# A change to a kernel

A Trainium2 kernel in raw Bass. Each change is traced through the code before it is run; then its result is given, and at the end why.

## The inputs

From the reference program:

~~~python
kernel_name = 'mk_prb_d1_jaxref_r4_92c536'
~~~

The reference program's inputs, by name, type and shape:

~~~text
L0_attn_x: float32 [4, 1024, 256]
L0_attn_W_qkv: float32 [256, 768]
L0_attn_b_qkv: float32 [768]
L0_attn_W_out: float32 [256, 256]
L0_attn_b_out: float32 [256]
L0_ffn_w_gate: float32 [16, 256]
L0_ffn_w1_e: float32 [16, 128, 256]
L0_ffn_w3_e: float32 [16, 128, 256]
L0_ffn_w2_e: float32 [16, 256, 128]
L0_ffn_w1_s: float32 [256, 256]
L0_ffn_w3_s: float32 [256, 256]
L0_ffn_w2_s: float32 [256, 256]
~~~

## The kernel

This version passes the check below. Parts that the changes do not touch are left out, as marked.

~~~python
from contextlib import ExitStack
import numpy as np
import concourse.bass as bass
from concourse import mybir
F32 = mybir.dt.float32
BF16 = mybir.dt.bfloat16
I32, U32 = mybir.dt.int32, mybir.dt.uint32
ALU = mybir.AluOpType
ACT = mybir.ActivationFunctionType
AX = mybir.AxisListType
P = 128
B, T, C = 4, 1024, 256
N = B * T
H, D = 16, 16
NT = N // P
TPB = T // P
CC = C // P
E, F = 16, 128
# ... lines 19 to 24 stand in the diff
NG = B * H // HG
GR = HG * D
QH = T // 2
# ... lines 28 to 34 left out
def need(eng, sem, n):
    if isinstance(n, int) and n <= 0:
        return
    eng.wait_ge(sem, n)
def wait_alone(eng, sem, n, passed):
    eng.wait_ge(sem, n)
    eng.sem_inc(passed, 1)
class Chain:
    def __init__(self, eng, sem, passed=None):
        self.eng, self.sem, self.passed, self.base, self.n = eng, sem, passed, 0, 0
    def link(self, ins):
        self.n += 1
        ins.then_inc(self.sem, 1)
        self.follow(self.passed)
# ... lines 49 to 52 left out
    def follow(self, passed):
        if passed is None:
            self.eng.wait_ge(self.sem, self.base + self.n)
        else:
            wait_alone(self.eng, self.sem, self.base + self.n, passed)
# ... lines 58 to 61 left out
def steps(eng, n, per, total, work):
    deepest = max(lag for lag, _ in work)
    def round_(j, count=per):
        for s in range(count):
            for lag, part in work:
                k = j * per + s - lag
                if isinstance(k, int) and not 0 <= k < total:
                    continue
                part(k, (s - lag) % per, j + (s - lag) // per)
    round_(0)
# ... lines 72 to 78 stand in the diff
        ps = lambda n, s: ctx.enter_context(nc.psum_tensor(n, s, F32))
        sem = lambda n: ctx.enter_context(nc.semaphore(n))
        xs = sb("xs", [P, NT, C])
# ... lines 82 to 88 left out
        ident = keep["ident"]
# ... lines 90 to 95 left out
        xn = sb("xn_a", [P, 4, C])
        xt = sb("xt_a", [P, 2, CC, P])
        qks = sb("qks", [P, 2, 2 * C])
        rc = sb("rc", [P, 2, 2 * C])
        rs = sb("rs", [P, 2, 2 * C])
        qr = sb("qr", [P, 2, 2 * C])
        r1 = sb("r1", [P, 2, 4, P])
# ... lines 103 to 108 stand in the diff
            rank=[P, TPB, G], ok=[P, TPB, G], ms=[P, TPB, E], top=[P, TPB, 8], a=[P, TPB, PAD + E], bq=[P, TPB, PAD + E],
            c=[P, TPB, PAD + E], ex2=[P, TPB, PAD + E], cnt=[P, TPB], ws=[P, TPB],
            kth=[P, TOPK], mw=[P, TPB, TOPK, E]).items()}
        pT = [ps(f"pT{i}", [P, 512]) for i in range(2)]
# ... lines 113 to 121 left out
        xn_ok, xT_ok, xt_ok = sem("xn_ok"), sem("xT_ok"), sem("xt_ok")
# ... lines 123 to 125 left out
        st_out = [sem(f"st_out{i}") for i in range(2)]
        v_out = [sem(f"v_out{i}") for i in range(2)]
# ... lines 128 to 133 stand in the diff
        TURN, PROJ, ROT, BACK, SPLIT = 2, 3, 4, 6, 7
        @block.sync
        def _(sp):
            sp.dma_start(brow[:, 0:3 * C], b_qkv.rearrange("(a c) -> a c", a=1)).then_inc(b_in, 16)
            sp.dma_start(xs[:, 0:TPB, :], x_tiles[0]).then_inc(x_in[0], 16)
            sp.dma_start(wsb[:], w_qkvg.rearrange("(c p) n -> p c n", p=P)).then_inc(w_in, 16)
            for b in range(1, B):
                sp.dma_start(xs[:, b * TPB:(b + 1) * TPB, :], x_tiles[b]).then_inc(x_in[b], 16)
            sp.dma_start(ropesb[:], rope.rearrange("(n p) a d -> p n a d", p=P)).then_inc(c_in, 16)
# ... lines 143 to 145 left out
            def store_xn(k, t, b):
                sp.wait_ge(xn_ok, k + 1)
                sp.dma_start(s_xn[bass.ds(k * P, P), :], xn[:, t % 4, :]).then_inc(xn_out[t % 4], 16)
            def store_v(k, t, b):
                sp.wait_ge(vs_ok, k + 1)
                sp.dma_start(s_v[bass.ds(k * P, P), :, :], vst[:, t % 2, :, :]).then_inc(v_out[t % 2], 16)
            def store_parts(k, t, b):
# ... lines 153 to 161 left out
                for part in range(3):
                    for blk in range(4):
# ... lines 164 to 166 left out
                        else:
                            dst = s_k[bass.ds(b, 1), part, :, heads, hh * QH:(hh + 1) * QH]
                        sp.dma_start(dst.rearrange("b d h t -> (b h) d t"), stg[:, hh, part, blk, :])\
                            .then_inc(st_out[hh], 16)
            steps(sp, B, TPB, NT, [(0, store_xn), (PROJ, store_v), (SPLIT, store_parts)])
            for i in range(2):
                sp.wait_ge(v_out[i], 16 * NT // 2)
            load_values(sp, s_v, first["vt"], 0, 0, first["v_in"])
            for i in range(2):
# ... lines 176 to 181 stand in the diff
            own.link(nc.gpsimd.memset(ident[:], 0.0))
            nc.gpsimd.affine_select(out=ident[:], in_=ident[:], compare_op=ALU.not_equal, fill=1.0, base=0,
                                    pattern=[[-1, P]], channel_multiplier=1).then_inc(id_ok, 1)
            nc.gpsimd.memset(ones3[:], 1.0).then_inc(ones_ok, 1)
            nc.gpsimd.memset(vst[:], 1.0).then_inc(ones_ok, 1)
            nc.gpsimd.memset(keep["ones"][:], 1.0).then_inc(mats_ok, 1)
            below = keep["below"]
# ... lines 189 to 194 stand in the diff
            pool.wait_ge(c_in, 16)
            def sines(k, t, b):
                sl = t % 2
                pool.wait_ge(qks_ok, k + 1)
                need(pool, qr_ok, k - 1)
                src = qks[:, sl, :].rearrange("p (h d) -> p h d", d=D)
                dst = rs[:, sl, :].rearrange("p (h d) -> p h d", d=D)
# ... lines 202 to 205 left out
                nc.gpsimd.tensor_tensor(dst[:, :, hd:D], src[:, :, 0:hd],
                                        sn[:, :, hd:D].to_broadcast([P, 2 * H, hd]), ALU.mult).then_inc(rs_ok, 1)
                nc.gpsimd.tensor_tensor(rc[:, sl, :].rearrange("p (h d) -> p h d", d=D), src,
                                        ropesb[:, t, 0:1, :].to_broadcast([P, 2 * H, D]), ALU.mult).then_inc(rc_ok, 1)
            def part3(k, t, b):
                sl, hh, c0 = t % 2, t // 4, (t % 4) * P
# ... lines 212 to 216 left out
        def _(dve):
            own = Chain(dve, dve_own)
            v = nc.vector
            v.memset(brow[:, 3 * C:W], 0.0).then_inc(b0_ok, 1)
# ... lines 221 to 227 left out
            def spread(t0, t1):
                for t in range(t0, t1):
                    last = v.bn_aggr(mv[:, t, :], bnst[:, t, :])
# ... lines 231 to 241 left out
            for t in range(TPB):
                last = v.bn_stats(bnst[:, t, :], xs[:, t, :])
# ... lines 244 to 255 left out
            def other_stats(k, t, b):
                if not isinstance(k, int):
                    return
                if t < 6:
                    for n in range(TPB + 4 * t, TPB + 4 * t + 4):
                        dve.wait_ge(x_in[n // TPB], 16)
                        last = v.bn_stats(bnst[:, n, :], xs[:, n, :])
                    if t == 5:
                        last.then_inc(stats_ok, 1)
                if t == 6:
                    dve.wait_ge(stats_ok, 1)
                    for n in range(TPB, NT):
                        last = v.bn_aggr(mv[:, n, :], bnst[:, n, :])
                    last.then_inc(stats_ok, 1)
# ... lines 270 to 305 left out
        def _(act):
# ... lines 307 to 314 left out
            def root(k, t, b):
# ... lines 316 to 321 stand in the diff
                nc.scalar.activation(xt[:, t % 2, :, :], pT[t % 2][:, 0:C].rearrange("p (c n) -> p c n", c=CC),
                                     ACT.Copy).then_inc(xt_ok, 1)
# ... lines 324 to 353 left out
        def _(pe):
            pe.wait_ge(id_ok, 1)
            pe.wait_ge(ones_ok, 1)
            pe.wait_ge(w_in, 16)
            pe.wait_ge(b3_in, 48)
            def turn(k, t, b):
                pe.wait_ge(xn_ok, k + 1)
                need(pe, xt_ok, k - 1)
                for c in range(CC):
                    mm = pe.transpose(pT[t % 2][:, c * P:(c + 1) * P], xn[:, t % 4, c * P:(c + 1) * P], ident[:])
                mm.then_inc(xT_ok, 1)
            def project(k, t, b):
                pe.wait_ge(xt_ok, k + 1)
                need(pe, qks_ok, k - 1)
                pe.matmul(pQ[t % 2][:, :], ones3[:], bias3[:, 0:2 * C], start=True, stop=False)
                for c in range(CC):
                    mm = pe.matmul(pQ[t % 2][:, :], xt[:, t % 2, c, :], wsb[:, c, 0:2 * C],
                                   start=False, stop=(c == CC - 1))
                mm.then_inc(qk_ok, 1)
                need(pe, lg_ok, k - 1)
                pe.matmul(pV[t % 2][:, 0:C + E], ones3[:], bias3[:, 2 * C:W], start=True, stop=False)
                for c in range(CC):
                    mm = pe.matmul(pV[t % 2][:, 0:C + E], xt[:, t % 2, c, :], wsb[:, c, 2 * C:W],
                                   start=False, stop=(c == CC - 1))
                mm.then_inc(vg_ok, 1)
            def back(k, t, b):
                pe.wait_ge(qr_ok, k + 1)
                need(pe, r1_ok, k - 1)
                for blk in range(4):
                    mm = pe.transpose(pR[t % 2][:, blk * P:(blk + 1) * P], qr[:, t % 2, blk * P:(blk + 1) * P],
                                      ident[:])
                mm.then_inc(qrT_ok, 1)
            steps(pe, B, TPB, NT, [(BACK, back), (TURN, turn), (PROJ, project)])
ROOT_LINKS, ROUTE_LINKS = 5, 42
PAD = 8
def route(nc, dve, own, gb, keep, b, piece, ex_ok, ex_used, sel_ok, passed):
# ... lines 390 to 393 left out
    rows = bass.ds(b * TPB, TPB)
# ... lines 395 to 417 left out
    if piece == 3:
# ... lines 419 to 423 left out
        for t in range(TPB):
            last = v.max(gb["top"][:, t, :], gb["ms"][:, t, :])
# ... lines 426 to 432 left out
    if piece == 5:
# ... lines 434 to 437 left out
        v.tensor_copy(keep["sel"][:, rows, :], gb["a"][:, :, PAD:]).then_inc(sel_ok, 1)
# ... lines 439 to 457 left out
QUADS = 16
# ... lines 459 to 463 left out
def halve(nc, own, a, width):
# ... lines 465 to 476 stand in the diff
    g.tensor_copy(plan["filled"][:], plan["ifull"][:]).then_inc(counters_ok, 1)
def plan_counts(nc, own, plan, keep, counters_ok, nt_ok):
    full = [P, E, NT]
    own.eng.wait_ge(counters_ok, 1)
    own.link(nc.vector.tensor_tensor(plan["full"][:], keep["tot"][:].unsqueeze(2).to_broadcast(full),
                                     plan["filled"][:].unsqueeze(1).to_broadcast(full), ALU.is_gt))
    nc.vector.tensor_reduce(plan["nt"][:], plan["full"][:], AX.X, ALU.add).then_inc(nt_ok, 1)
def plan_offsets(nc, own, plan, nt_ok, sums_ok):
    g = nc.gpsimd
    wait_alone(own.eng, nt_ok, 1, own.passed)
# ... lines 487 to 500 left out
    own.link(g.tensor_copy(keep["where"][:].rearrange("p (n k) -> p n k", k=TOPK), plan["prod"][:, :, :, 0]))
def plan_tiles(nc, own, plan, sums_ok, eid_ok):
# ... lines 503 to 507 left out
    nc.vector.tensor_scalar(plan["eidc"][:], plan["eidf"][:], float(E - 1), None, ALU.min).then_inc(eid_ok, 1)
Q_RUNS = [(0, 1, 3), (1, 1, 2), (2, 1, 1)]
K_RUNS = [(0, 3, 1), (0, 2, 1), (0, 1, 1)]
def load_operands(eng, s_q, s_k, qt, kt, gi, done):
    for src, dst, runs in ((s_q[0], qt[:, 0, :, :], Q_RUNS), (s_q[1], qt[:, 1, :, :], Q_RUNS), (s_k, kt, K_RUNS)):
        row = 0
        for part, count, rep in runs:
            heads = bass.ds(gi % 4 * HG, HG)
            parts = src[bass.ds(gi // 4, 1), part:part + count, :, heads, :].rearrange("b a d h t -> (b a) d (h t)")
            if rep > 1:
                parts = parts.to_broadcast([rep, D, parts.shape[2]])
            end = row + count * rep * D
            eng.dma_start(dst[row:end], parts).then_inc(done, 16)
            row = end
# ... lines 522 to 528 stand in the diff
        qt = [first["qt"], sb("qt1", [P, 2, HG, QH], BF16)]
        kt = [first["kt"], sb("kt1", [P, HG, T], BF16)]
        vt = [first["vt"], sb("vt1", [P, KC, HG * VW])]
# ... lines 532 to 538 left out
        on = sb("on", [P, 2, 4, HG, D])
        identb = sb("identb", [P, P], BF16)
        ident = keep["ident"]
# ... lines 542 to 545 left out
        qk_in = [first["qk_in"], sem("qk_in1")]
        v_in = [first["v_in"], sem("v_in1")]
# ... lines 548 to 551 left out
        mrow_in = [sem(f"mrow_in{i}") for i in range(2)]
        osb_ok, rec_ok = sem("osb_ok"), sem("rec_ok")
# ... lines 554 to 569 stand in the diff
            more = {2: ["out"], 10: ["out"], ROWS1: ["rows"], ROWS0: ["rows"]}.get(k, [])
            return tasks + more
        FIRST = AHEAD + 1
        FIRST_ROWS = 18
        before = [sum(len(uses(i)) for i in range(k)) for k in range(QUADS + 1)]
        PER = before[QUADS]
        def place(g, k, i):
            return FIRST + g * PER + before[k] + i
        @block.sync
        def _(sp):
            def load(buf, gi):
                load_operands(sp, s_q, s_k, qt[buf], kt[buf], gi, qk_in[buf])
            def load_v(buf, j, gg):
                load_values(sp, s_v, vt[buf], j, gg, v_in[buf])
            def rows(use, half, buf):
                sp.wait_ge(mx_free, use + 1)
                sp.dma_start(qt[buf][KR:KR + MR, half, :, :], mrow[:, half, :]).then_inc(mrow_in[half], 16)
            def store(use, half, j, gg):
                sp.wait_ge(mx_free, use + 1)
                dst = s_o[bass.ds((j // 2) * T + half * QH, QH), bass.ds((j % 2) * 2 * GR + gg * GR, GR)]
                sp.dma_start(dst.rearrange("(n p) c -> p n c", p=P),
                             on[:, half, :, :, :].rearrange("p n h d -> p n (h d)")).then_inc(o_out[half], 16)
# ... lines 592 to 611 left out
            def weights(g):
                w_in = keep["w_in"]
                if g == 0:
                    sp.wait_ge(eid_ok, 1)
                    for n in range(2):
                        sp.dma_start(keep["eid"][0:1, n * P:(n + 1) * P], plan["eidc"][:, n:n + 1])\
                            .then_inc(eid_in, 16)
                    sp.dma_start(keep["w13"][:], w13.rearrange("(c p) e n -> p c e n", p=P)).then_inc(w_in, 16)
                    return
                sp.dma_start(keep["w2"][:], w2).then_inc(w_in, 16)
                sp.dma_start(keep["w_out"][:], w_out.rearrange("(c p) n -> p c n", p=P)).then_inc(w_in, 16)
                sp.dma_start(keep["b_out"][:], b_out.rearrange("(a c) -> a c", a=1).to_broadcast([P, C]))\
                    .then_inc(w_in, 16)
# ... lines 625 to 631 stand in the diff
            sp.wait_ge(mrow_in[0], 16 * (NG + 1))
            sp.wait_ge(eid_in, 32)
        @block.gpsimd
        def _(pool):
            own = Chain(pool, pool_own, passed)
            own.link(nc.gpsimd.memset(identb[:], 0.0))
            nc.gpsimd.affine_select(out=identb[:], in_=identb[:], compare_op=ALU.not_equal, fill=1.0, base=0,
                                    pattern=[[-1, P]], channel_multiplier=1).then_inc(id_ok, 1)
            wait_alone(pool, id_ok, 1, passed)
            nc.gpsimd.memset(kt[1][KR:KR + MR, :, :], 1.0).then_inc(row1_ok, 1)
# ... lines 642 to 648 stand in the diff
                own.link(nc.gpsimd.tensor_scalar(mp[:, half, 0, :], mx[:, half, :], -1.0, 0.0, ALU.mult, ALU.add))
                own.link(nc.gpsimd.tensor_tensor(mrest[:], mx[:, half, :], mp[:, half, 0, :], ALU.add))
# ... lines 651 to 653 left out
            def send(n, sl, uses):
                if not (isinstance(uses, int) and uses == 0):
# ... lines 656 to 667 stand in the diff
                for gg in range(2):
                    g = j * 2 + gg
                    for half in (1, 0):
                        i = gg * 2 + 1 - half
                        split(2 * g + 2 - half, half, place(g, SWITCH - 1 if half else SWITCH + 7, 1))
                        if not isinstance(j, int):
                            send(4 * j + i, i % 2, 2 * j + i // 2)
# ... lines 675 to 683 stand in the diff
            for i in range(2):
                wait_alone(pool, plan_out[i], 64 * NT // 2, passed)
        @block.scalar
        def _(act):
            def body(j):
                for gg in range(2):
                    g = j * 2 + gg
                    for k in range(QUADS):
                        q = g * QUADS + k
                        need(act, pv_ok, q - 1)
                        for i in range(4):
                            act.wait_ge(st_ok, q * 4 + i + 1)
                            nc.scalar.activation(pr[:, (k % 2) * 4 + i, :], pst[i % 2][:, :], ACT.Exp, scale=SCALE)\
                                .then_inc(exp_ok, 1)
                            if k % 8 == 1 and i == 1:
                                u = 2 * g + k // 8 - 1
                                if not (isinstance(u, int) and u < 0):
                                    take_o(u, (k // 8 + 1) % 2)
            def take_o(u, half):
                act.wait_ge(pv_ok, 8 * (u + 1))
                nc.scalar.activation(osb[:, :], po[half][:, :], ACT.Copy).then_inc(osb_ok, 1)
            act.wait_ge(pre_ok, 1)
            nc.scalar.activation(keep["tot"][:], pst[1][:, 0:E], ACT.Copy).then_inc(keep_ok, 1)
            act.wait_ge(pre_ok, 2)
            nc.scalar.activation(keep["pre"][:].rearrange("p n e -> p (n e)"), po[1][:, :], ACT.Copy)\
                .then_inc(keep_ok, 1)
            act.wait_ge(po_ok, 1)
            rounds(act, NG // 2, body)
            take_o(2 * NG - 1, 1)
        @block.vector
        def _(dve):
# ... lines 715 to 719 left out
            def maxrows(use, slot, half, sent):
                dve.wait_ge(mx_full, use + 1)
                need(dve, mrow_in[half], 16 * sent)
                nc.vector.tensor_copy(mrow[:, half, :], pm[slot][0:48, 0, 0:P]).then_inc(mx_free, 1)
            def normalise(use, slot, half, u, outs):
                dve.wait_ge(mx_full, use + 1)
                o = pm[slot][:, 0, :].rearrange("p (m w) -> p m w", w=32)
                nc.vector.reciprocal(rec[:].unsqueeze(2), o[:, :, D:VW]).then_inc(rec_ok, 1)
                dve.wait_ge(rec_ok, u + 1)
                need(dve, o_out[half], outs * 16)
                nc.vector.tensor_tensor(on[:, half, :, :, :].rearrange("p n h d -> p (n h) d"), o[:, :, 0:D],
                                        rec[:].unsqueeze(2).to_broadcast([P, 16, D]), ALU.mult).then_inc(mx_free, 1)
            planned = Chain(dve, plan_dve)
# ... lines 733 to 741 left out
            def body(j):
                for gg in range(2):
                    g = j * 2 + gg
                    for k in range(QUADS):
# ... lines 746 to 749 left out
                        for i, what in enumerate(uses(k)):
                            use = place(g, k, i)
                            slot = (FIRST + before[k] + i) % 2
# ... lines 753 to 768 left out
        def _(pe):
# ... lines 770 to 827 left out
            def body(j):
                for gg in range(2):
                    g = j * 2 + gg
                    for k in range(QUADS):
# ... lines 832 to 844 left out
                        slots = [(FIRST + before[k] + i) % 2 for i in range(len(us))]
# ... lines 846 to 870 left out
            end = FIRST + NG * PER
            turn_out(end % 2, end, 2 * NG - 1)
BUF_D, EARLY = 8, 4
def load_token_tile(eng, x, s_xn, s_o, keep, k, buf):
    rows = bass.ds(k * P, P)
    done = keep["in_ok"][buf]
# ... lines 877 to 892 stand in the diff
        ht = sb("ht_c", [P, 2, P])
        ys = sb("ys_c", [P, 4, C])
# ... lines 895 to 901 stand in the diff
            sem("c_" + n) for n in ("xT_ok", "xt_ok", "gu_ok", "sg_ok", "hb_ok", "hT_ok", "ht_ok", "yy_ok", "ys_ok"))
        passed = sem("passed_c")
        block = ctx.enter_context(nc.Block())
        UP, HT, DOWN = 1, 3, 4
        @block.sync
# ... lines 907 to 936 stand in the diff
                act.wait_ge(xT_ok, k + 1)
                need(act, gu_ok, k - 1)
                nc.scalar.activation(xt[:, t % 2, :, :], pT[t % 2][:, 0:C].rearrange("p (c n) -> p c n", c=CC),
                                     ACT.Copy).then_inc(xt_ok, 1)
            def silu(k, t, j):
                act.wait_ge(gu_ok, k + 1)
                need(act, hb_ok, k - 1)
                nc.scalar.activation(sg[:, t % 2, :], pG[t % 2][:, 0:F], ACT.Silu).then_inc(sg_ok, 1)
# ... lines 945 to 954 stand in the diff
                nc.vector.tensor_copy(ys[:, t % 4, :], pY[t % 2][:, 0:C]).then_inc(ys_ok, 1)
            def turned(k, t, j):
                dve.wait_ge(hT_ok, k + 1)
                need(dve, yy_ok, k - 1)
                nc.vector.tensor_copy(ht[:, t % 2, :], pH[t % 2][:, 0:P]).then_inc(ht_ok, 1)
            def gated(k, t, j):
                dve.wait_ge(sg_ok, k + 1)
                need(dve, hT_ok, k - 1)
                nc.vector.tensor_tensor(hb[:, t % 2, :], pG[t % 2][:, F:2 * F], sg[:, t % 2, :], ALU.mult)\
                    .then_inc(hb_ok, 1)
            steps(dve, NX // PER, PER, NX, [(DOWN, output), (HT, turned), (UP, gated)])
# ... lines 966 to 975 stand in the diff
                if t % LOOK == 0:
                    pe.load(expert[t:t + LOOK], eid[0:1, bass.ds(k, LOOK)])
            def chosen(t):
                return bass.ds(pe.snap(expert[t], min_val=0, max_val=E - 1), 1)
            def turn(k, t, j):
                pe.wait_ge(g_in[t], 16 * (j + 1))
                need(pe, xt_ok, k - 1)
                for c in range(CC):
                    mm = pe.transpose(pT[t % 2][:, c * P:(c + 1) * P], xg[:, t, c * P:(c + 1) * P], ident[:])
                mm.then_inc(xT_ok, 1)
            def up(k, t, j):
                pe.wait_ge(xt_ok, k + 1)
# ... lines 988 to 992 left out
                mm.then_inc(gu_ok, 1)
            def turn_h(k, t, j):
                pe.wait_ge(hb_ok, k + 1)
                need(pe, ht_ok, k - 1)
                pe.transpose(pH[t % 2][:, 0:P], hb[:, t % 2, :], ident[:]).then_inc(hT_ok, 1)
            def down(k, t, j):
                pe.wait_ge(ht_ok, k + 1)
# ... lines 1000 to 1003 left out
            steps(pe, NX // PER, PER, NX, [(0, look_up), (0, turn), (DOWN, down), (HT, turn_h), (UP, up)])
def stage_d(nc, x, s_xn, s_o, s_y, out, keep):
    PER, HALF, BUF = 8, 4, BUF_D
    used = lambda t, j, n: j * PER // n + t // n
    with ExitStack() as ctx:
        sb = lambda n, s, d=F32: ctx.enter_context(nc.sbuf_tensor(n, s, d))
        sem = lambda n: ctx.enter_context(nc.semaphore(n))
# ... lines 1011 to 1017 stand in the diff
        hb = sb("hb_d", [P, 2, NS, F])
        ht = sb("ht_d", [P, 2, NS, P])
        ys = sb("ys_d", [P, 2, C])
        ident = keep["ident"]
        pT, pG, pH, pA = ([ctx.enter_context(nc.psum_tensor(f"d_{n}{i}", [P, 512], F32)) for i in range(2)]
# ... lines 1023 to 1030 stand in the diff
        od = out.rearrange("b t c -> (b t) c")
        UP, HT, SUM, DOWN = 1, 3, 3, 4
        @block.sync
        def _(sp):
            def load(k, t, j):
                if isinstance(k, int) and k < EARLY:
                    return
# ... lines 1038 to 1066 stand in the diff
                act.wait_ge(xT_ok, k + 1)
                need(act, pa_ok, k - BUF + 1)
                nc.scalar.activation(xot[:, t % BUF, :, :], pT[t % 2][:, :].rearrange("p (k n) -> p k n", k=4), ACT.Copy)\
                    .then_inc(xt_ok, 1)
            def silu(k, t, j):
                act.wait_ge(gu_ok, k + 1)
                need(act, hb_ok, k - 1)
                nc.scalar.activation(sg[:, t % 2, :, :],
                                     pG[t % 2][:, :].rearrange("p (s g f) -> p s g f", s=NS, g=2)[:, :, 0, :], ACT.Silu)\
                    .then_inc(sg_ok, 1)
            steps(act, NT // PER, PER, NT, [(0, turned), (UP, silu)])
        @block.vector
        def _(dve):
            own = Chain(dve, dve_own)
            v = nc.vector
            def output(k, t, j):
                dve.wait_ge(pa_ok, k + 1)
                dve.wait_ge(acc_ok, k + 1)
                need(dve, y_out[t % 2], used(t, j, 2) * 16)
                v.tensor_tensor(ys[:, t % 2, :], pA[t % 2][:, 0:C], acc[:, t % 2, :], ALU.add).then_inc(ys_ok, 1)
            def turned(k, t, j):
                dve.wait_ge(hT_ok, k + 1)
                need(dve, pa_ok, k - 1)
                v.tensor_copy(ht[:, t % 2, :, :], pH[t % 2][:, 0:NS * P].rearrange("p (s n) -> p s n", s=NS))\
                    .then_inc(ht_ok, 1)
            def gated(k, t, j):
                dve.wait_ge(sg_ok, k + 1)
                need(dve, hT_ok, k - 1)
                v.tensor_tensor(hb[:, t % 2, :, :],
                                pG[t % 2][:, :].rearrange("p (s g f) -> p s g f", s=NS, g=2)[:, :, 1, :],
                                sg[:, t % 2, :, :], ALU.mult).then_inc(hb_ok, 1)
            def combine(k, t, j):
                own.base, own.n = k * TOPK, 0
# ... lines 1100 to 1106 stand in the diff
                                                 in1=acc[:, t % 2, :], op0=ALU.mult, op1=ALU.add)
                    if n < TOPK - 1:
                        own.link(ins)
                ins.then_inc(acc_ok, 1)
            steps(dve, NT // PER, PER, NT, [(DOWN, output), (HT, turned), (UP, gated), (SUM, combine)])
        @block.tensor
        def _(pe):
            def turn(k, t, j):
                pe.wait_ge(in_ok[t % BUF], 48 * (used(t, j, BUF) + 1))
                need(pe, xt_ok, k - 1)
                for n in range(4):
                    mm = pe.transpose(pT[t % 2][:, n * P:(n + 1) * P],
                                      xo[:, t % BUF, n // 2, (n % 2) * P:(n % 2 + 1) * P], ident[:])
                mm.then_inc(xT_ok, 1)
            def up(k, t, j):
                pe.wait_ge(xt_ok, k + 1)
                need(pe, hb_ok, k - 1)
                for c in range(CC):
                    mm = pe.matmul(pG[t % 2][:, :], xot[:, t % BUF, c, :],
                                   w13[:, c, E:E + NS, :].rearrange("p s n -> p (s n)"),
                                   start=(c == 0), stop=(c == CC - 1))
                mm.then_inc(gu_ok, 1)
            def turn_h(k, t, j):
                pe.wait_ge(hb_ok, k + 1)
                need(pe, ht_ok, k - 1)
                for n in range(NS):
                    mm = pe.transpose(pH[t % 2][:, n * P:(n + 1) * P], hb[:, t % 2, n, :], ident[:])
                mm.then_inc(hT_ok, 1)
            def down(k, t, j):
                pe.wait_ge(ht_ok, k + 1)
                need(pe, ys_ok, k - 1)
                for c in range(CC):
                    pe.matmul(pA[t % 2][:, 0:C], xot[:, t % BUF, 2 + c, :], wo[:, c, :], start=(c == 0), stop=False)
                for n in range(NS):
                    mm = pe.matmul(pA[t % 2][:, 0:C], ht[:, t % 2, n, :], w2[:, E + n, :], start=False,
                                   stop=(n == NS - 1))
                mm.then_inc(pa_ok, 1)
            steps(pe, NT // PER, PER, NT, [(0, turn), (DOWN, down), (HT, turn_h), (UP, up)])
def program(nc, x, w_qkvg, b_qkv, rope, w13, w2, w_out, b_out, out):
    s_q = nc.dram_tensor("s_q", [2, B, 3, D, H, QH], BF16).ap()
    s_k = nc.dram_tensor("s_k", [B, 3, D, H, T], BF16).ap()
# ... lines 1148 to 1155 stand in the diff
            sel=sb("sel", [P, NT, E], BF16),
            mk=sb("mk", [P, NT, TOPK, E]),
            wk=sb("wk", [P, NT, TOPK]),
            pre=sb("pre", [P, NT, E]),
            tot=sb("tot", [P, E]),
            cntf=sb("cntf", [P, E]), cnt=sb("cnt", [P, E], BF16),
            ones=sb("ones", [P, P], BF16), below=sb("below", [P, P], BF16),
# ... lines 1163 to 1169 stand in the diff
            w_in=ctx.enter_context(nc.semaphore("w_in_c")))
# ... lines 1171 to 1180 stand in the diff
    angle = (np.arange(T, dtype=np.float32)[:, None] * inv[None, :]).astype(np.float64)
# ... lines 1182 to 1206 left out
~~~

## The check

Each version is built for the chip and then run in the instruction-level simulator with its race detector on. The run must end, and the outputs must be finite and agree with the reference within bounds. A version can fail by a data race, a semaphore race, a deadlock, NaN or inf, wrong values, a read of memory that it has not written, or a refusal by the build. The simulator fills memory that was never written with NaN and refuses most reads of bytes that still belong to an earlier tile.

## Change 1, to the kernel above

~~~diff
--- before.py
+++ after.py
@@ -19,6 +19,7 @@
 NS = 2
 G, TOPG, TOPK = 4, 2, 4
 NX = N * TOPK // P + E
+RW = C + 1
 EPS = 1e-5
 ROPE_BASE = 10000.0
 HG = 4
@@ -72,7 +73,7 @@
     with eng.Fori(1, n) as j:
         round_(j)
     round_(n, deepest)
-def stage_a(nc, x, w_qkvg, b_qkv, rope, s_q, s_k, s_v, s_xn, keep, first):
+def stage_a(nc, x, w_qkvg, b_qkv, rope, s_q, s_k, s_v, s_xn, s_xg, keep, first):
     W = 3 * C + E
     with ExitStack() as ctx:
         sb = lambda n, s, d=F32: ctx.enter_context(nc.sbuf_tensor(n, s, d))
@@ -103,6 +104,7 @@
         stg = sb("stg", [P, 2, 3, 4, 4 * P], BF16)
         vst = sb("vst", [P, 2, H, VW])
         lg = sb("lg", [P, NT, E])
+        blank, spare, ispare = sb("blank", [P, C]), sb("spare", [P, NX]), sb("ispare", [P, NX], I32)
         gb = {n: sb("g_" + n, sh) for n, sh in dict(
             ex=[P, TPB, E], sc=[P, TPB, E], hi=[P, TPB * G, 2], lo=[P, TPB * G, 2], m1=[P, TPB * G],
             m2=[P, TPB * G], gs=[P, TPB, G], gt=[P, TPB, G, G], ge=[P, TPB, G, G], lt4=[P, G, G],
@@ -128,6 +130,7 @@
         xn_out = [sem(f"xn_out{i}") for i in range(4)]
         lg_ok, ex_ok, ex_used = sem("lg_ok"), sem("ex_ok"), sem("ex_used")
         sel_ok, mats_ok = sem("sel_ok"), sem("mats_ok")
+        spare_ok, blank_out = sem("spare_ok"), sem("blank_out")
         passed, passed_dve = sem("passed_a"), sem("passed_dve_a")
         block = ctx.enter_context(nc.Block())
         x_tiles = x.rearrange("b (n p) c -> b p n c", p=P)
@@ -176,6 +179,7 @@
                 sp.wait_ge(st_out[i], 12 * 16 * B)
                 sp.wait_ge(xn_out[2 * i], 16 * NT // 4)
                 sp.wait_ge(xn_out[2 * i + 1], 16 * NT // 4)
+            sp.wait_ge(blank_out, 32)
         @block.gpsimd
         def _(pool):
             own = Chain(pool, pool_own)
@@ -189,6 +193,9 @@
             own.link(nc.gpsimd.memset(below[:], 1.0))
             nc.gpsimd.affine_select(out=below[:], in_=below[:], compare_op=ALU.is_gt, fill=0.0, base=0,
                                     pattern=[[1, P]], channel_multiplier=-1).then_inc(mats_ok, 1)
+            nc.gpsimd.memset(blank[:], 0.0).then_inc(spare_ok, 1)
+            own.link(nc.gpsimd.iota(ispare[:], [[P, NX]], base=N * TOPK, channel_multiplier=1))
+            nc.gpsimd.tensor_copy(spare[:], ispare[:]).then_inc(spare_ok, 1)
             pool.wait_ge(mats_ok, 2)
             nc.gpsimd.memset(first["kt"][KR:KR + MR, :, :], 1.0).then_inc(mats_ok, 1)
             pool.wait_ge(mats_ok, 3)
@@ -316,6 +323,11 @@
                 if isinstance(k, int) and t == 6:
                     act.wait_ge(var_ok, 2)
                     nc.scalar.activation(std[:, TPB:NT], var[:, TPB:NT], ACT.Sqrt).then_inc(std_ok, 1)
+                    act.wait_ge(spare_ok, 2)
+                    slots = s_xg.rearrange("(n p) w -> p n w", p=P)
+                    act.dma_start(slots[:, :, 0:C], blank[:].unsqueeze(1).to_broadcast([P, NX, C])).then_inc(blank_out, 16)
+                    act.dma_start(slots[:, :, C:RW], spare[:].unsqueeze(2), allow_slow_non_contiguous=True)\
+                        .then_inc(blank_out, 16)
             def turn(k, t, b):
                 act.wait_ge(xT_ok, k + 1)
                 need(act, vg_ok, k - 1)
@@ -465,12 +477,10 @@
     while width > 1:
         width //= 2
         own.link(nc.gpsimd.tensor_tensor(a[..., 0:width], a[..., 0:width], a[..., width:2 * width], ALU.add))
-def plan_counters(nc, own, plan, s_idx, zero_out, counters_ok):
+def plan_counters(nc, own, plan, counters_ok):
     g = nc.gpsimd
-    own.link(g.memset(plan["zero"][:], 0.0))
-    g.dma_start(s_idx.rearrange("(p n) a -> p (n a)", p=P), plan["zero"][:]).then_inc(zero_out, 16)
-    own.link(g.iota(plan["itok"][:], [[P, NT]], base=0, channel_multiplier=1))
-    own.link(g.tensor_copy(plan["tok"][:], plan["itok"][:]))
+    own.link(g.iota(plan["itok"][:], [[P * TOPK, NT], [1, TOPK]], base=0, channel_multiplier=TOPK))
+    own.link(g.tensor_copy(plan["tok"][:], plan["itok"][:].rearrange("p (n k) -> p n k", k=TOPK)))
     own.link(g.iota(plan["itile"][:], [[P, 2]], base=0, channel_multiplier=1))
     own.link(g.tensor_copy(plan["tile"][:], plan["itile"][:]))
     own.link(g.iota(plan["ifull"][:], [[P, NT]], base=0, channel_multiplier=0))
@@ -522,7 +532,7 @@
 def load_values(eng, s_v, vt, j, gg, done):
     eng.dma_start(vt[:, :, :], s_v[bass.ds((j // 2) * T, T), bass.ds((j % 2) * 2 * HG + gg * HG, HG), :]
                   .rearrange("(n p) h w -> p n (h w)", p=P)).then_inc(done, 16)
-def stage_b(nc, s_q, s_k, s_v, s_o, s_idx, w13, w2, w_out, b_out, keep, first):
+def stage_b(nc, s_q, s_k, s_v, s_o, s_xn, s_xg, w13, w2, w_out, b_out, keep, first):
     with ExitStack() as ctx:
         sb = lambda n, s, d=F32: ctx.enter_context(nc.sbuf_tensor(n, s, d))
         sem = lambda n: ctx.enter_context(nc.semaphore(n))
@@ -554,16 +564,18 @@
         o_out = [sem(f"o_out{i}") for i in range(2)]
         pool_own, passed = sem("pool_own_b"), sem("passed_b")
         plan = {n: sb("p_" + n, sh, d) for n, sh, d in (
-            ("zero", [P, NX], F32), ("itok", [P, NT], I32), ("tok", [P, NT], F32), ("itile", [P, 2], I32),
+             ("itok", [P, NT * TOPK], I32), ("tok", [P, NT, TOPK], F32),
+            ("itile", [P, 2], I32),
             ("tile", [P, 2], F32), ("ifull", [P, NT], I32), ("full", [P, E, NT], F32), ("c0", [P, E], F32),
             ("c1", [P, E], F32), ("nt", [P, E], F32), ("off", [P, E], F32), ("pos", [P, NT, E], F32),
             ("prod", [P, NT, TOPK, E], F32),
             ("le", [P, 2, E], F32), ("eidf", [P, 2], F32), ("eidc", [P, 2], I32), ("filled", [P, NT], F32),
-            ("slot", [P, 2, TOPK], U32), ("data", [P, 2], F32))}
-        plan_own, zero_out, slot_ok = sem("plan_own"), sem("zero_out"), sem("slot_ok")
+            ("slot", [P, 2, TOPK], U32), ("rows", [P, 2, TOPK, RW], F32))}
+        plan_own, slot_ok = sem("plan_own"), sem("slot_ok")
         eid_ok, eid_in = sem("eid_ok"), sem("eid_in")
         counters_ok, nt_ok, sums_ok, plan_dve = sem("counters_ok"), sem("nt_ok"), sem("sums_ok"), sem("plan_dve")
         plan_out = [sem(f"plan_out{i}") for i in range(2)]
+        row_in = [sem(f"row_in{i}") for i in range(2)]
         block = ctx.enter_context(nc.Block())
         def uses(k):
             tasks = [(AHEAD + 2 * k + i) % 32 for i in range(2)]
@@ -625,7 +637,6 @@
             rounds(sp, NG // 2, body)
             for i in range(2):
                 sp.wait_ge(plan_out[i], 64 * NT // 2)
-            sp.dma_start(keep["idf"][:], s_idx.rearrange("(q a p) o -> a q (p o)", q=2, p=P)).then_inc(keep["idf_in"], 16)
             store(FIRST + NG * PER, 1, NG // 2 - 1, 1)
             for i in range(2):
                 sp.wait_ge(o_out[i], 16 * NG)
@@ -642,7 +653,7 @@
             wait_alone(pool, row1_ok, 1, passed)
             start = own.n
             planned = Chain(pool, plan_own, passed)
-            plan_counters(nc, planned, plan, s_idx, zero_out, counters_ok)
+            plan_counters(nc, planned, plan, counters_ok)
             def split(n, half, last_use):
                 own.base, own.n = start + n * 4, 0
                 wait_alone(pool, mx_free, last_use + 1, passed)
@@ -656,12 +667,16 @@
                     wait_alone(pool, plan_out[sl], 64 * uses, passed)
                 nc.gpsimd.tensor_copy(plan["slot"][:, sl, :], keep["where"][:, bass.ds(n * TOPK, TOPK)])\
                     .then_inc(slot_ok, 1)
-                nc.gpsimd.tensor_copy(plan["data"][:, sl:sl + 1], plan["tok"][:, bass.ds(n, 1)]).then_inc(slot_ok, 1)
+                nc.gpsimd.tensor_copy(plan["rows"][:, sl, :, C:RW], plan["tok"][:, bass.ds(n, 1), :].rearrange("p a k -> p k a"))\
+                    .then_inc(slot_ok, 1)
+                pool.dma_start(plan["rows"][:, sl, :, 0:C],
+                               s_xn[bass.ds(n * P, P), :].unsqueeze(1).to_broadcast([P, TOPK, C])).then_inc(row_in[sl], 16)
                 wait_alone(pool, slot_ok, 2 * (n + 1), passed)
+                wait_alone(pool, row_in[sl], 16 * (uses + 1), passed)
                 for k in range(TOPK):
                     pool.indirect_dma_start(
-                        out=s_idx, out_offset=bass.IndirectOffsetOnAxis(ap=plan["slot"][:, sl, k:k + 1], axis=0),
-                        in_=plan["data"][:, sl:sl + 1], in_offset=None).then_inc(plan_out[sl], 16)
+                        out=s_xg, out_offset=bass.IndirectOffsetOnAxis(ap=plan["slot"][:, sl, k:k + 1], axis=0),
+                        in_=plan["rows"][:, sl, k, :], in_offset=None).then_inc(plan_out[sl], 16)
             split(0, 0, 15)
             plan_offsets(nc, planned, plan, nt_ok, sums_ok)
             def body(j):
@@ -675,9 +690,7 @@
                         elif i == 0:
                             wait_alone(pool, keep_ok, 2, passed)
                             plan_places(nc, planned, plan, keep)
-                        elif i == 1:
-                            wait_alone(pool, zero_out, 16, passed)
-                        else:
+                        elif i > 1:
                             for n in (2 * i - 4, 2 * i - 3):
                                 send(n, n % 2, n // 2)
             rounds(pool, NG // 2, body)
@@ -877,16 +890,14 @@
     eng.dma_start(keep["xr"][:, buf, :], x.rearrange("b t c -> (b t) c")[rows, :]).then_inc(done, 16)
     eng.dma_start(keep["xo"][:, buf, 0, :], s_xn[rows, :]).then_inc(done, 16)
     eng.dma_start(keep["xo"][:, buf, 1, :], s_o[rows, :]).then_inc(done, 16)
-def stage_c(nc, x, s_xn, s_o, s_idx, s_y, keep):
+def stage_c(nc, x, s_xn, s_o, s_xg, s_y, keep):
     PER, HALF = 8, 4
     with ExitStack() as ctx:
         sb = lambda n, s, d=F32: ctx.enter_context(nc.sbuf_tensor(n, s, d))
         sem = lambda n: ctx.enter_context(nc.semaphore(n))
         w13, w2, eid = keep["w13"], keep["w2"], keep["eid"]
-        idf, idf_in = keep["idf"], keep["idf_in"]
-        idx = sb("idx", [P, NX], U32)
-        slot = sb("slot_c", [P, 2, HALF], U32)
-        xg = sb("xg", [P, PER, C])
+        slot = sb("slot_c", [P, PER], U32)
+        xg = sb("xg", [P, PER, RW])
         xt = sb("xt_c", [P, 2, CC, P])
         sg = sb("sg_c", [P, 2, F])
         hb = sb("hb_c", [P, 2, F])
@@ -895,7 +906,7 @@
         ident = keep["ident"]
         pT, pG, pH, pY = ([ctx.enter_context(nc.psum_tensor(f"c_{n}{i}", [P, 512], F32)) for i in range(2)]
                           for n in ("pT", "pG", "pH", "pY"))
-        idT_ok, idx_ok, slot_ok = (sem("c_" + n) for n in ("idT_ok", "idx_ok", "slot_ok"))
+        slot_ok = sem("c_slot_ok")
         g_in = [sem(f"g_in{i}") for i in range(PER)]
         y_out = [sem(f"yc_out{i}") for i in range(4)]
         xT_ok, xt_ok, gu_ok, sg_ok, hb_ok, hT_ok, ht_ok, yy_ok, ys_ok = (
@@ -907,30 +918,27 @@
         def _(sp):
             for k in range(EARLY):
                 load_token_tile(sp, x, s_xn, s_o, keep, k, k)
-            def store(k, t, j):
-                sp.wait_ge(ys_ok, k + 1)
-                sp.dma_start(s_y[bass.ds(k * P, P), :], ys[:, t % 4, :]).then_inc(y_out[t % 4], 16)
-            steps(sp, NX // PER, PER, NX, [(DOWN, store)])
-            for i in range(4):
-                sp.wait_ge(y_out[i], 16 * NX // 4)
+            def load(k, t, j):
+                need(sp, xT_ok, k - PER + 1)
+                need(sp, slot_ok, k - PER + 1)
+                sp.dma_start(xg[:, t, :], s_xg[bass.ds(k * P, P), :]).then_inc(g_in[t], 16)
+            steps(sp, NX // PER, PER, NX, [(0, load)])
         @block.gpsimd
         def _(pool):
-            pool.wait_ge(idx_ok, 1)
-            def gather(k, t, j):
-                half = t // HALF
-                if t % HALF == 0:
-                    if not isinstance(j, int):
-                        for i in range(HALF):
-                            wait_alone(pool, g_in[t + i], 16 * j, passed)
-                    nc.gpsimd.tensor_copy(slot[:, half, :], idx[:, bass.ds(k, HALF)]).then_inc(slot_ok, 1)
-                    wait_alone(pool, slot_ok, 2 * j + half + 1, passed)
+            def place(k, t, j):
+                wait_alone(pool, g_in[t], 16 * (j + 1), passed)
                 if not isinstance(j, int):
-                    wait_alone(pool, xT_ok, k - PER + 1, passed)
+                    wait_alone(pool, y_out[t % 4], 16 * (2 * j + t // 4 - 1), passed)
+                nc.gpsimd.tensor_copy(slot[:, t:t + 1], xg[:, t, C:RW]).then_inc(slot_ok, 1)
+            def store(k, t, j):
+                wait_alone(pool, slot_ok, k + 1, passed)
+                wait_alone(pool, ys_ok, k + 1, passed)
                 pool.indirect_dma_start(
-                    out=xg[:, t, :], out_offset=None, in_=s_xn,
-                    in_offset=bass.IndirectOffsetOnAxis(ap=slot[:, half, t % HALF:t % HALF + 1], axis=0))\
-                    .then_inc(g_in[t], 16)
-            steps(pool, NX // PER, PER, NX, [(0, gather)])
+                    out=s_y, out_offset=bass.IndirectOffsetOnAxis(ap=slot[:, t:t + 1], axis=0),
+                    in_=ys[:, t % 4, :], in_offset=None).then_inc(y_out[t % 4], 16)
+            steps(pool, NX // PER, PER, NX, [(DOWN, store), (0, place)])
+            for i in range(4):
+                wait_alone(pool, y_out[i], 16 * NX // 4, passed)
         @block.scalar
         def _(act):
             def turned(k, t, j):
@@ -945,10 +953,6 @@
             steps(act, NX // PER, PER, NX, [(0, turned), (UP, silu)])
         @block.vector
         def _(dve):
-            dve.wait_ge(idT_ok, 2)
-            for q in range(2):
-                last = nc.vector.tensor_copy(idx[:, q * NX // 2:(q + 1) * NX // 2], pT[q][:, 0:NX // 2])
-            last.then_inc(idx_ok, 1)
             def output(k, t, j):
                 dve.wait_ge(yy_ok, k + 1)
                 need(dve, y_out[t % 4], (2 * j + t // 4) * 16)
@@ -966,10 +970,6 @@
         @block.tensor
         def _(pe):
             pe.wait_ge(keep["w_in"], 64)
-            pe.wait_ge(idf_in, 16)
-            for q in range(2):
-                pe.transpose(pT[q][:, 0:NX // 2], idf[:, q, :], ident[0:NX // 2, 0:NX // 2]).then_inc(idT_ok, 1)
-            pe.wait_ge(idx_ok, 1)
             LOOK = 4
             expert = [pe.alloc_register(f"expert{t}") for t in range(PER)]
             def look_up(k, t, j):
@@ -1011,7 +1011,6 @@
         w13, w2, wo, bo = keep["w13"], keep["w2"], keep["w_out"], keep["b_out"]
         xr, xo, in_ok = keep["xr"], keep["xo"], keep["in_ok"]
         xot = sb("xot", [P, BUF, 4, P])
-        slot = sb("slot_d", [P, 2, HALF * TOPK], U32)
         yg = sb("yg", [P, BUF, TOPK, C])
         acc = sb("acc", [P, 2, C])
         sg = sb("sg_d", [P, 2, NS, F])
@@ -1023,8 +1022,8 @@
                           for n in ("pT", "pG", "pH", "pA"))
         yg_in = [sem(f"yg_in{i}") for i in range(BUF)]
         y_out = [sem(f"yd_out{i}") for i in range(2)]
-        slot_ok, xT_ok, xt_ok, gu_ok, sg_ok, hb_ok, hT_ok, ht_ok, pa_ok, acc_ok, ys_ok = (
-            sem("d_" + n) for n in ("slot_ok", "xT_ok", "xt_ok", "gu_ok", "sg_ok", "hb_ok", "hT_ok", "ht_ok",
+        xT_ok, xt_ok, gu_ok, sg_ok, hb_ok, hT_ok, ht_ok, pa_ok, acc_ok, ys_ok = (
+            sem("d_" + n) for n in ("xT_ok", "xt_ok", "gu_ok", "sg_ok", "hb_ok", "hT_ok", "ht_ok",
                                     "pa_ok", "acc_ok", "ys_ok"))
         dve_own, passed = sem("dve_own_d"), sem("passed_d")
         block = ctx.enter_context(nc.Block())
@@ -1038,29 +1037,16 @@
                 need(sp, xT_ok, k - BUF + 1)
                 need(sp, acc_ok, k - BUF + 1)
                 load_token_tile(sp, x, s_xn, s_o, keep, k, t % BUF)
+            def load_y(k, t, j):
+                need(sp, acc_ok, k - BUF + 1)
+                rows = s_y[bass.ds(k * P * TOPK, P * TOPK), :].rearrange("(p r) c -> p r c", r=TOPK)
+                sp.dma_start(yg[:, t % BUF, :, :], rows).then_inc(yg_in[t % BUF], 16)
             def store(k, t, j):
                 sp.wait_ge(ys_ok, k + 1)
                 sp.dma_start(od[bass.ds(k * P, P), :], ys[:, t % 2, :]).then_inc(y_out[t % 2], 16)
-            steps(sp, NT // PER, PER, NT, [(0, load), (DOWN + 1, store)])
+            steps(sp, NT // PER, PER, NT, [(0, load), (0, load_y), (DOWN + 1, store)])
             for i in range(2):
                 sp.wait_ge(y_out[i], 16 * NT // 2)
-        @block.gpsimd
-        def _(pool):
-            def gather(k, t, j):
-                half = t // HALF
-                if t % HALF == 0:
-                    if not isinstance(j, int):
-                        wait_alone(pool, acc_ok, k - HALF, passed)
-                    nc.gpsimd.tensor_copy(slot[:, half, :], keep["where"][:, bass.ds(k * TOPK, HALF * TOPK)])\
-                        .then_inc(slot_ok, 1)
-                    wait_alone(pool, slot_ok, 2 * j + half + 1, passed)
-                for n in range(TOPK):
-                    place = (t % HALF) * TOPK + n
-                    pool.indirect_dma_start(
-                        out=yg[:, t % BUF, n, :], out_offset=None, in_=s_y,
-                        in_offset=bass.IndirectOffsetOnAxis(ap=slot[:, half, place:place + 1], axis=0))\
-                        .then_inc(yg_in[t % BUF], 16)
-            steps(pool, NT // PER, PER, NT, [(0, gather)])
         @block.scalar
         def _(act):
             def turned(k, t, j):
@@ -1100,7 +1086,7 @@
                 dve.wait_ge(in_ok[t % BUF], 48 * (used(t, j, BUF) + 1))
                 need(dve, ys_ok, k - 1)
                 own.link(v.tensor_tensor(acc[:, t % 2, :], xr[:, t % BUF, :], bo[:], ALU.add))
-                dve.wait_ge(yg_in[t % BUF], 64 * (used(t, j, BUF) + 1))
+                dve.wait_ge(yg_in[t % BUF], 16 * (used(t, j, BUF) + 1))
                 for n in range(TOPK):
                     w = keep["wk"][:, bass.ds(k, 1), n:n + 1].rearrange("p a b -> p (a b)")
                     ins = v.scalar_tensor_tensor(out=acc[:, t % 2, :], in0=yg[:, t % BUF, n, :], scalar=w,
@@ -1148,8 +1134,8 @@
     s_v = nc.dram_tensor("s_v", [N, H, VW], F32).ap()
     s_xn = nc.dram_tensor("s_xn", [N, C], F32).ap()
     s_o = nc.dram_tensor("s_o", [N, C], F32).ap()
-    s_idx = nc.dram_tensor("s_idx", [NX * P, 1], F32).ap()
-    s_y = nc.dram_tensor("s_y", [NX * P, C], F32).ap()
+    s_xg = nc.dram_tensor("s_xg", [NX * P, RW], F32).ap()
+    s_y = nc.dram_tensor("s_y", [N * TOPK + NX * P, C], F32).ap()
     with ExitStack() as ctx:
         sb = lambda n, shape, d=F32: ctx.enter_context(nc.sbuf_tensor(n, shape, d))
         keep = dict(
@@ -1163,7 +1149,6 @@
             where=sb("where", [P, NT * TOPK], U32),
             eid=sb("eid", [1, 2 * P], I32),
             ident=sb("ident", [P, P]),
-            idf=sb("idf", [NX // 2, 2, P]), idf_in=ctx.enter_context(nc.semaphore("idf_in")),
             w13=sb("w13s", [P, CC, E + NS, 2 * F]), w2=sb("w2s", [P, E + NS, C]),
             w_out=sb("wos", [P, CC, C]), b_out=sb("bos", [P, C]),
             in_ok=[ctx.enter_context(nc.semaphore(f"in_ok{i}")) for i in range(BUF_D)],
@@ -1171,10 +1156,10 @@
         first = dict(
             qt=sb("qt0", [P, 2, HG, QH], BF16), kt=sb("kt0", [P, HG, T], BF16), vt=sb("vt0", [P, KC, HG * VW]),
             qk_in=ctx.enter_context(nc.semaphore("qk_in0")), v_in=ctx.enter_context(nc.semaphore("v_in0")))
-        stage_a(nc, x, w_qkvg, b_qkv, rope, s_q, s_k, s_v, s_xn, keep, first)
-        stage_b(nc, s_q, s_k, s_v, s_o, s_idx, w13, w2, w_out, b_out, keep, first)
+        stage_a(nc, x, w_qkvg, b_qkv, rope, s_q, s_k, s_v, s_xn, s_xg, keep, first)
+        stage_b(nc, s_q, s_k, s_v, s_o, s_xn, s_xg, w13, w2, w_out, b_out, keep, first)
         keep.update(xr=sb("xr", [P, BUF_D, C]), xo=sb("xo", [P, BUF_D, 2, C]))
-        stage_c(nc, x, s_xn, s_o, s_idx, s_y, keep)
+        stage_c(nc, x, s_xn, s_o, s_xg, s_y, keep)
         stage_d(nc, x, s_xn, s_o, s_y, out, keep)
 def rope_table():
     inv = (1.0 / ROPE_BASE ** (np.arange(0, D, 2, dtype=np.float32) / np.float32(D))).astype(np.float32)
~~~

### Trace

1. Hunks in order.
- `RW = C + 1` = 257; `stage_a` takes `s_xg`.
- New tiles `blank`, `spare`, `ispare`; semaphores `spare_ok`, `blank_out`; SP of stage a ends on `blank_out >= 32`.
- Pool fills the three tiles; ACT `root` issues two DMAs that prefill `s_xg`.
- `plan_counters` loses the zeroing of `s_idx`; `tok` becomes [P, NT, TOPK].
- Stage b: `rows` [P, 2, 4, 257], `row_in`; the `idf` load and the `zero_out` wait go; `send` loads `s_xn` rows and scatters into `s_xg`.
- Stage c: `slot` [P, 8], `xg` [P, 8, 257]; SP loads `xg`; pool `place` and `store` scatter into `s_y`; the idx transpose goes from DVE and PE.
- Stage d: pool gather removed, SP `load_y` added, `yg_in` wait 64 to 16.
- `s_xg` [NX*P, 257]; `s_y` [N*TOPK + NX*P, C].

2. Indices. NX = 4096*4/128 + 16 = 144. `spare[p, n]` = 16384 + 128n + p, at most 34815; `s_y` has 16384 + 18432 = 34816 rows. `tok[p, n, k]` = 512n + 4p + k = 4*token + k. `load_y` reads rows 512k onward as `(p r) c`, row 512k + 4p + r, which matches. All 16384 rows are written if `where` names distinct slots; padding slots keep their own `spare` index, so no scatter repeats a destination. All values are below 2^24, exact in fp32.

3. Stage a prefill. `memset(blank)` and `tensor_copy(spare, ispare)` each add 1 to `spare_ok`; the copy follows the linked iota; `act.wait_ge(spare_ok, 2)` needs both. Does the block run more than once? It needs an int k and t == 6. In `round_(0)` one k qualifies; the tail round starts at k = 32 - lag and passes the range test only up to k = 31, so t = 6 needs lag 2 or more. The lag of `root` is left out; the existing Sqrt under the same condition waits on `var_ok >= 2` once. One pass gives 32, met by `sp.wait_ge(blank_out, 32)`. The two DMAs write columns 0:256 and 256:257, disjoint. Descriptors: 8 partitions times 144 = 1152 per engine, far below 65,535. The zero step lies on a source in a non-leading dim.

4. Added pool link. `own.link` on the iota counts itself through `own.n`. The other users of `pool_own` in stage a are the linked memsets of `ident` and `below`.

5. `send`. For use 0 of each `sl`, n = 0 and 1, no earlier reader exists. For uses > 0, `plan_out[sl] >= 64 * uses` precedes the writes of `slot` and `rows`: n = 2 waits 64, n = 31 (sl 1, uses 15) waits 960. The copy into `C:RW` and the DMA into `0:C` touch disjoint bytes. `slot_ok >= 2(n+1)` covers both copies; `row_in[sl] >= 16(uses+1)` is 16 at n = 0 and 256 at n = 31, with one DMA in flight per semaphore. The next increment of `row_in[sl]` is issued by pool after its own wait. `tok` was written under `own.link`. `s_xn` was waited on at the end of stage a (`xn_out`). The removed `zero_out` wait is replaced by `blank_out` in the previous block. `plan_out` still ends at 64*16 = 1024, waited by pool and SP before stage c.

6. Stage c `load`. `xg[:, t]` has two readers: the PE transposes (`xT_ok`) and the pool copy (`slot_ok`). At k = 8, both waits are for 1: tile 0 turned and its index copied. At k = 143 both are 136. In round 0 the values are at most 0 and `need` skips them; inside `Fori` they are at least 1. Both readers wait `g_in[t] >= 16(j+1)` before their increment, so the next increment of `g_in[t]` follows both waits.

7. Stage c `place`, overwrite of `slot[:, t]`. Its previous reader is the scatter of tile k - 8. Tile k is use 2j + t//4 of `y_out[t % 4]`; tile k - 8 is two uses earlier and complete at 16(2j + t//4 - 1). k = 8: 16, tile 0. k = 12: 32, tile 4. k = 143: j = 17, 16*34 = 544, tile 135 (use 33). The overwrite is ordered against its reader.

8. Can another increment meet that wait? Pool order in step s is `store(k - 4)` then `place(k)`. At j = 1, s = 0: `store(4)` issues its scatter on `y_out[0]`, and then `place(8)` waits `y_out[0] >= 16`. Two scatters, tiles 0 and 4, feed this semaphore, and the Trainium skill, page "DMA: Bandwidth & Descriptors", warns that with two DMAs in flight on one semaphore the later one can fill the count of the earlier. The chain: `store(4)` waits `ys_ok >= 5`; `output(4)` on DVE first runs `need(dve, y_out[0], 16)` with j = 0, t = 4, before its copy increments `ys_ok`. So scatter 0 has fully landed and been observed before scatter 4 is issued. The value 16 is reached by scatter 0 alone, and pool inherits that order through `ys_ok`. In general `output(k-4)` waits 16 times use(k-4) = 16(use(k) - 1), the same value `place(k)` waits for: k = 143, `output(139)` has t = 3, j = 17, value 544. The wait in `place` is already satisfied by an ordered predecessor, though it executes while the count is climbing from 16 toward 32; no ordering of increments lets scatter 4 supply the first 16.

9. `store`. `slot_ok >= k+1` and `ys_ok >= k+1` cover both operands. `ys[:, t % 4]` reuse is guarded by the DVE wait of step 8. The fp32 to uint32 copy handles exact integers, SBUF to SBUF on pool. Final waits: 16*36 = 576 per semaphore, matching 36 stores.

10. Deadlock in stage c? `place(k)` needs `load(k)`, which needs `place(k-8)` and `turn(k-8)`. `store(k-4)` needs `output(k-4)`, needing `down(k-4)` and scatter k-8, issued earlier on pool. On PE `down(k-4)` follows `turn(k)`, needing `load(k)`, needing `place(k-8)`, earlier in pool order than `store(k-4)`. Every edge points backward. The removed PE wait on `idx_ok` guarded only the idx use of `pT`.

11. Padding rows are zeros instead of token 0; silu(0)*0 = 0, finite, and they land in spare rows nobody reads.

12. Stage d. `load_y(k)` waits `acc_ok >= k - 7`, raised by the last `scalar_tensor_tensor` of `combine(k-8)`, whose earlier reads of `yg` are linked. One DMA per use gives 16(used+1): k = 0: 16; k = 31: 64. `load_y(k)` needs `combine(k-8)`, well behind; `store(k-5)` needs `output(k-5)`, whose loads are already issued. `s_y` is complete by step 9.

13. Space. Stage a grows by 1024 + 576 + 576 = 2176 bytes per partition, stage b by about 8.2 KiB + 0.8 KiB less `zero` and `idf`. Several tile shapes are left out, so the totals cannot be formed; `keep` weights (about 57 KiB) make a refusal conceivable but not shown.

14. No certain fault was found. The riskiest new access is the `slot[:, t]` overwrite in `place` with its wait on `y_out` while a later scatter is in flight, closed by `need(dve, y_out[t % 4], (2 * j + t // 4) * 16)` through `ys_ok`. Residual risks are space and the broadcast DMAs. The version is expected to pass.

Verdict before the run: it passes the check (chance of passing: 66 in 100).

### Result

The version failed with a data race.

~~~text
RaceCondition: Serialization hazard (Pool instruction with Q7 core 6 writing SBUF partitions 96-111 then Pool instruction with Q7 core 0 writing SBUF partitions 96-111): the earlier instruction is Pool instruction #15 and engine Pool is only synchronized with Pool instructions through #14 when the current instruction issues; two Q7 cores both reading, or both writing, the same 16 SBUF partitions at the same time can corrupt data and hang the Pool engine (seen on trn2 hardware). Make the Pool engine wait for the earlier instruction's completion before it issues the current one.
Earlier instruction:
I-437 :  PL TensorCopy wait:S[pool_own_a]>=3 out=[dt.float32@spare_set:[[144, 128], [1, 144]]] in=[dt.int32@ispare_set:[[144, 128], [1, 144]]]  update:S[spare_ok]++1
Current instruction:
I-439 :  PL Memset wait:S[mats_ok]>=2 out=[dt.bfloat16@kt0_set+393216:[[4096, 3], [1, 4096]]] mode=Const constant=16256  update:S[mats_ok]++1
~~~

## Trying a fix

The message pairs two Pool instructions of stage a: I-437, the added `tensor_copy(spare[:], ispare[:])`, Pool instruction #15, and I-439, the older `memset(first["kt"][KR:KR + MR, :, :], 1.0)`. The offset 393216 over a row of 4096 elements puts the memset's start at partition 96. Q7 cores are counted from an operand's start partition, so core 0 writes there, while core 6 of the copy, which starts at partition 0, writes 96-111. I-439 waits only on `mats_ok` >= 2, raised by the `ones` memset and the `below` select, both before the copy; the iota's link covers Pool through #14. The copy's `then_inc(spare_ok, 1)` is waited on by ACT alone. Pool itself must wait `spare_ok` >= 2, directly after the copy. The stage b memset of `kt[1]` already has waits on both sides.

~~~diff
--- before.py
+++ after.py
@@ -197,4 +197,5 @@
             own.link(nc.gpsimd.iota(ispare[:], [[P, NX]], base=N * TOPK, channel_multiplier=1))
             nc.gpsimd.tensor_copy(spare[:], ispare[:]).then_inc(spare_ok, 1)
+            pool.wait_ge(spare_ok, 2)
             pool.wait_ge(mats_ok, 2)
             nc.gpsimd.memset(first["kt"][KR:KR + MR, :, :], 1.0).then_inc(mats_ok, 1)
~~~

`spare_ok` gets exactly two increments, from the `blank` memset and the copy, both on Pool before the new wait, so the count of 2 proves the copy complete and cannot deadlock. ACT's own wait for 2 is untouched, and no semaphore or SBUF space is added. The run stopped early in stage a, so a later fault in the scatters, the broadcast DMAs or stage c's waits could still be hidden; the build itself was accepted. Chance of passing: 77 in 100.

The patched version passed the check.

The pass confirms that Pool's missing wait on the copy was the reported fault and that no other one stops the check; no chip ran the patched version. The patch cures the fault: `spare_ok >= 2` is the order that the memset lacked. The wait need not stand directly after the copy; anywhere between the copy and the memset would do. It gives up only the overlap of the copy with that memset, and every line of the change stays. No other printed place shows the same slip.

## Why change 1 failed

The deciding rule is that two Q7 cores must not both read, or both write, the same 16 SBUF partitions at once, even in different tensors. The Trainium skill, page "GPSIMD Engine Reference", states that consecutive Pool instructions are no barrier between cores.

In the passing kernel `pool.wait_ge(mats_ok, 2)` was enough, because it covered the `affine_select` on `below`, then the last Pool instruction before the memset. The message says that this can corrupt data and hang the Pool engine, as seen on trn2 hardware; this version itself was not run on a chip.

The trace in hindsight. No step visited the instruction that follows the added Pool lines. Step 3 followed `spare_ok` only to its reader: "`act.wait_ge(spare_ok, 2)` needs both". Step 4, "Added pool link", checked only the chain count. Neither asked whether a Pool instruction on a different tensor needs an order.

The hunk's own context lines hinted that it can: `pool.wait_ge(mats_ok, 2)` before the `first["kt"]` memset and `pool.wait_ge(mats_ok, 3)` after it make Pool wait on itself around an instruction that shares no bytes with its neighbours. Asking what the first wait still covered after the insertion would have exposed the copy. `K_RUNS` fills 6 × 16 = 96 rows, pointing to a start at partition 96.

Step 14's "The version is expected to pass" falls with this, and so does its naming of the `slot[:, t]` overwrite in `place` as the riskiest new access. Its residual risks, space and the broadcast DMAs, did not stop the patched version. Smaller slips: in step 13 `rows` is 8224 bytes, 8.0 KiB; in step 3 "In `round_(0)` one k qualifies" is stated without its condition, a lag of 0 or 1, and the lag of `root` is left out.

To carry over. When Pool instructions are inserted just above a wait that Pool makes on its own semaphore, check that the wait still covers the last inserted instruction. This matters where the operands of the two instructions start at different partitions, so that two different Q7 cores both read, or both write, the same 16 partitions, even in another tensor.
